# A change to a kernel

A Trainium2 kernel in raw Bass for eight cores. Each change is traced through the code before it is run; then its result is given, and at the end why.

## The inputs

From the reference program:

~~~python
kernel_name = 'mk_macaron_d1_jaxref_1024_dc22c5'
~~~

The reference program's inputs, by name, type and shape, before any split over the cores:

~~~text
L0_attn_x: float32 [2, 8192, 1024]
L0_attn_w_disp: float32 [1024, 256]
L0_attn_b_disp: float32 [256]
L0_attn_w_val: float32 [1024, 1024]
L0_attn_b_val: float32 [1024]
L0_attn_rel_pos_emb: float32 [32, 16]
L0_attn_w_state: float32 [16, 16]
L0_attn_b_state: float32 [16]
L0_attn_w_strain: float32 [16, 16]
L0_attn_b_strain: float32 [16]
L0_attn_w_state_i: float32 [16, 16]
L0_attn_w_state_j: float32 [16, 16]
L0_attn_w_pos: float32 [16, 16]
L0_attn_w_bond_out: float32 [16, 1]
L0_attn_b_bond_out: float32 [1]
L0_attn_w_damage: float32 [16, 16]
L0_attn_b_damage: float32 [16]
L0_attn_w_damage_out: float32 [16, 1]
L0_attn_b_damage_out: float32 [1]
L0_attn_w_cproj: float32 [1024, 1024]
L0_attn_b_cproj: float32 [1024]
L0_ffn_W1: float32 [1024, 4096]
L0_ffn_b1: float32 [4096]
L0_ffn_quantum_phases: float32 [4096]
L0_ffn_quantum_weights_real: float32 [4096]
L0_ffn_quantum_weights_imag: float32 [4096]
L0_ffn_W2: float32 [4096, 1024]
L0_ffn_b2: float32 [1024]
~~~

## The kernel

This version passes the check below. Parts that the changes do not touch are left out, as marked.

~~~python
import math
import numpy as np
import concourse.bass as bass
import concourse.mybir as mybir
from concourse.bass import AP
from concourse.bass_utils import run_bass_kernel_spmd
F32 = mybir.dt.float32
F32R = mybir.dt.float32r
AF = mybir.ActivationFunctionType
AL = mybir.AluOpType
AX = mybir.AxisListType
B, T, C = 2, 8192, 1024
NH, BD, HS, DELTA = 16, 16, 64, 32
DFF = 4096
NCORE = 8
TC = 2048
NCHUNK, CH = 4, 512
NJT, JT = 4, 128
HB, HALO = 64, 62
XS = HB + CH
QS = XS // 2
TCOL = HALO + CH
KC = C // 128
NU = 32
SLOT = 7 * 512
SROW = NH * 128
EPS = 1e-5
NEG = -1.0e30
TWOPI, PI, HPI = 2.0 * math.pi, math.pi, math.pi / 2.0
_CACHE = {}
class Marks:
    def __init__(self, nc, table, known):
        self.nc, self.table, self.known, self.sems, self.now = nc, table, known, {}, {}
    def sem(self, name):
        if name not in self.sems:
            self.sems[name] = self.nc.alloc_semaphore("s_" + name)
        return self.sems[name]
    def up(self, name, point=0, by=1):
        self.now[name] = self.now.get(name, 0) + by
        self.table[name, point] = self.now[name]
        return self.sem(name), by
    def dma(self, name, point=0):
        return self.up(name, point, 16)
    def at(self, name, point=0):
        return self.sem(name), self.table[name, point] if self.known else 1
    def last(self, name):
        return self.sem(name), self.now[name]
UNITS = ([("f1", 0, r) for r in range(4)] + [("f1", 1, r) for r in range(4)]
# ... lines 49 to 52 left out
B11, T3, B21, B22, T1, T2, T4 = range(7)
B12 = T3
def program(nc, M):
    up, dma, at = M.up, M.dma, M.at
    din = {}
    def DI(name, shape):
        din[name] = nc.dram_tensor(name, list(shape), F32, kind="ExternalInput")
        return din[name]
    xT = DI("xT", (C, 128 + TC))
# ... lines 62 to 66 left out
    for nm in ("bd_state", "bd_strain", "bd_damage", "bd_si", "bd_sj"):
        DI(nm, (128, 128))
    DI("master_bond", (128, 35))
    DI("master_dmg", (128, 35))
    DI("perm", (128, 256))
    DI("relpeT", (BD, DELTA))
    DI("wpos", (BD, 128))
    for nm in ("theta_t", "wreal_t", "wimag_t", "b1_t"):
        DI(nm, (128, 32))
    DI("b2_t", (128, 8))
    DI("bdisp_t", (128, 2))
    DI("bval_t", (128, 8))
    DI("bcproj_t", (128, 8))
    for nm in ("bstate_rep", "bstrain_rep", "bdmg_rep", "bdmgout_rep", "bbond_rep"):
        DI(nm, (128, 1))
    DI("iden", (128, 128))
    DI("invc", (NCHUNK, 128, TCOL - 31))
    DI("qmask", (128, HALO))
    DI("expmask", (128, 124))
    out_d = nc.dram_tensor("out", [C, TC], F32, kind="ExternalOutput")
    scratch = nc.dram_tensor("scratch", [NJT * 128 * SROW], F32, kind="Internal")
    sb = {}
    def SA(name, cols, parts=128):
        sb[name] = nc.alloc_sbuf_tensor(name, [parts, cols], F32)
        return sb[name].ap()
    x_b = SA("x_b", KC * XS)
# ... lines 93 to 95 left out
    mast_b = SA("mast_b", 35)
    mast_d = SA("mast_d", 35)
    perm_s = SA("perm_s", 256)
    iden_s = SA("iden_s", 128)
    bd_s = SA("bd_s", 5 * 128)
    ones_r = nc.alloc_sbuf_tensor("ones_r", [128, 128], F32R).ap()
    ones_f = SA("ones_f", 128)
    kq = SA("kq", 32)
    th = SA("th", 32)
    b1h = SA("b1h", 32)
    b2h = SA("b2h", 8)
    bdisps = SA("bdisps", 2)
    bvalc = SA("bvalc", 8)
    bcpcol = SA("bcpcol", 8)
    bstater = SA("bstater", 1)
    bstrainr = SA("bstrainr", 1)
    bdmgr = SA("bdmgr", 1)
    bdmgor = SA("bdmgor", 1)
    bbondr = SA("bbondr", 1)
    e_rep = SA("e_rep", 32)
    qmask_s = SA("qmask_s", HALO)
    expmask_s = SA("expmask_s", 124)
    tr_th, tr_wi, tr_s, tr_c, tr_m = (SA("tr%d" % i, 32) for i in range(5))
    wpos_s = SA("wpos_s", 128, parts=16)
    relpe_s = SA("relpe_s", 32, parts=16)
    lnt = SA("lnt", 3 * QS)
    sums = SA("sums", 64)
    ARENA = 32256
# ... lines 124 to 128 left out
    O_Q, O_LNB, O_H, O_SIN = 0, 4 * 4 * QS, 8064, 10368
    O_MEAN, O_RSTD = 13824, 13824 + XS
    O_S1, O_S5, O_U2, O_U3 = (14976 + i * QS for i in range(4))
    O_ACTS = (16128, 24192)
    O_PRE_B, O_PRE_D, O_ACT_B, O_ACT_D = 0, 2048, 4096, 6144
    O_DISP, O_SQ, O_INVC = 0, 2 * TCOL, 4 * TCOL
    O_WTM, O_WSH = (0, 2048), (4096, 6144)
    O_VAL, O_VALS, O_XN, O_SIG = 8192, 12288, 16384, 16384
    O_ATT, O_QB, O_PB, O_RB = 20992, 25088, 26236, 27384
    O_ST, O_EX, O_BV, O_WBL = 28532, (19456, 19968), 29680, (30704, 31216)
    O_EST = (28532, 18432, 29044, 18944)
    def ar(off, n):
        return arena[:, off:off + n]
    def ar_r(off, n):
        return arena_r[:, off:off + n]
    def grid(name, width, off, *dims):
        return AP(sb[name], off, [[width, 128]] + [list(d) for d in dims])
    def agrid(off, *dims):
        return grid("arena", ARENA, off, *dims)
    def agrid_r(off, *dims):
        return grid("arena_r", ARENA, off, *dims)
    ps = [nc.alloc_psum_tensor("ps%d" % i, [128, 512], F32).ap() for i in range(8)]
    def half_of(key):
        return QS if key[0] in ("a", "ln1", "ln2") and key[1] == 0 else CH // 2
    def x_off(key, kk):
        return kk * XS + (0 if half_of(key) == QS else HB)
    def x_of(key, kk):
        o = x_off(key, kk)
        return x_b[:, o:o + 2 * half_of(key)]
    def x_main(kk):
        return x_b[:, kk * XS + HB:(kk + 1) * XS]
    def xn_of(key, kk):
        o = O_XN + x_off(key, kk)
        return ar(o, 2 * half_of(key))
    def xn_main(kk):
        return ar(O_XN + kk * XS + HB, CH)
    def lnb(kk, which, n):
        return ar_r(O_LNB + kk * 2 * XS + which * XS, n)
    def slot_of(p, g):
        return (g + (NU if p[0] == "a" else 0)) % 3
    def set_of(p, g):
        if p[0] == "a":
            return 4 * ((g + 1) % 2)
        return 4 * (((g + 1) if g >= 28 and p[1] < NCHUNK - 1 else g) % 2)
    def before(p, g):
        return (p, g - 1) if g > 0 else (("b", p[1] - 1), NU - 1) if p[0] == "a" and p[1] else None
    def hidden(p, g):
        f, b, r = UNITS[g]
        return O_H + (r % 2) * 2 * XS
    def rhs(p, g, typ, kt):
        nh = half_of(p)
        f, b, r = UNITS[g]
        base = O_Q if f == "f1" else O_ACTS[b % 2]
        return ar(base + typ * 4 * QS + kt * nh, nh)
    def f1_index(b, r):
        return UNITS.index(("f1", b, r))
    def sh3(off, at0, n, shift=0):
        return agrid(off + at0 + shift, (TCOL, 2), (1, n))
    def halves(off):
        return agrid(off, (CH, 2), (1, CH))
    def val(j, lo, n):
        return ar(O_VAL + j * C + lo, n)
    def vals(j, lo, n):
        return ar(O_VALS + j * C + lo, n)
    def wblock(off, n):
        return wr[:, off:off + n]
    BD_STATE, BD_STRAIN, BD_DAMAGE, BD_SI, BD_SJ = (
        bd_s[:, i * 128:(i + 1) * 128] for i in range(5))
    QPR = ((BD_STATE, O_QB), (BD_STRAIN, O_PB), (BD_DAMAGE, O_RB))
    W_DISP = 3584
    W_VAL = [5632 + 512 * i for i in range(10)] + [512 * i for i in range(6)]
    W_CP = [2048, 3584, 4608, 5632, 6656, 7680, 8704, 9728]
    CONSTS = [
        (tr_th, "theta_t"), (kq, "wreal_t"), (tr_wi, "wimag_t"), (b1h, "b1_t"), (b2h, "b2_t"),
        (wpos_s, "wpos"), (relpe_s, "relpeT"), (bstrainr, "bstrain_rep"),
        (iden_s, "iden"), (perm_s, "perm"), (mast_b, "master_bond"), (mast_d, "master_dmg"),
        (BD_STATE, "bd_state"), (BD_STRAIN, "bd_strain"), (BD_DAMAGE, "bd_damage"),
        (BD_SI, "bd_si"), (BD_SJ, "bd_sj"),
        (bdisps, "bdisp_t"), (bvalc, "bval_t"), (bcpcol, "bcproj_t"), (bstater, "bstate_rep"),
        (bdmgr, "bdmg_rep"), (bdmgor, "bdmgout_rep"), (bbondr, "bbond_rep"),
        (qmask_s, "qmask"), (expmask_s, "expmask"),
    ]
    ORDER = (0, 2, 1, 3)
    VT = [(n, j) for n in range(2) for j in range(NJT)]
    VBANK = (0, 1, 3, 1, 3, 0, 2, 0)
    def val_steps(d):
        d0, first = (0, 16) if d < 16 else (16, 40)
        lo = min(24, -(-24 * (d - d0) // 15))
        hi = min(24, -(-24 * (d - d0 + 1) // 15))
        return [((first + k) // 8, (first + k) % 8) for k in range(lo, hi)]
    VAL_END = [max([d for d in range(DELTA) if (t, KC - 1) in val_steps(d)], default=-1)
               for t in range(8)]
    def cast_on_act(key, kk):
        return (key[0] == "ln1" and key[1] > 0) or (key[0] == "ln2" and kk < 6)
    def tensor_program(pe):
        def stats(key, kks, base):
            nh = half_of(key)
            for kk in kks:
                pe.wait_ge(*at("cast_a" if cast_on_act(key, kk) else "cast_d", (key, kk)))
                for half in range(2):
                    pe.matmul(ps[base + half][:, 0:nh], ones_r,
                              lnb(kk, 0, 2 * nh)[:, half * nh:(half + 1) * nh],
                              start=(kk == 0), stop=(kk == KC - 1))
                pe.wait_ge(*at("square", (key, kk)))
                for half in range(2):
                    mm = pe.matmul(ps[base + 2 + half][:, 0:nh], ones_r,
                                   lnb(kk, 1, 2 * nh)[:, half * nh:(half + 1) * nh],
                                   start=(kk == 0), stop=(kk == KC - 1))
                mm.then_inc(*up("sums", (key, kk)))
        def unit(p, g):
# ... lines 239 to 241 left out
            def product(a, typ, bank, opens, signal):
                for kt in range(4):
                    mm = pe.matmul(ps[bank][:, 0:nh], wr[:, w0 + a * 512 + kt * 128:
                                                         w0 + a * 512 + (kt + 1) * 128],
                                   rhs(p, g, typ, kt), start=(opens and kt == 0),
                                   stop=(kt == 3), skip_group_check=not opens)
                mm.then_inc(*up(signal, (p, g)))
            def activations(typ):
                if first:
                    ln = ("ln1" if p[0] == "a" else "ln3", p[1])
                    pe.wait_ge(*at("xn", (ln, typ)))
            pe.wait_ge(*at("w%d" % slot_of(p, g), (p, g)))
            if f == "f2":
                pe.wait_ge(*at("act_t", (p, f1_index(b, 3))))
            if p[0] == "a" and p[1] == 0 and g < 2:
                if g == 1:
                    pe.wait_ge(*at("stat_read", (("ln1", 0), 1)))
# ... lines 259 to 262 left out
            elif p[0] == "b" and g == 1:
                pe.wait_ge(*at("stat_read", (("ln3", p[1]), 1)))
            elif set_of(p, g) != set_of(p, g - 2):
# ... lines 266 to 268 left out
                else:
                    pe.wait_ge(*at("stat_read", (("ln1", p[1] + 1), 1)))
# ... lines 271 to 309 left out
        def estimates(c, j):
            if j >= 2:
                pe.wait_ge(*at("shifted", (c, j - 2)))
            else:
                pe.wait_ge(*at("logit", (c, 3)))
            for i in range(4):
                mm = pe.matmul(ps[j % 2][:, i * 128:(i + 1) * 128],
                               ar(O_EST[i] + j * 128, 128),
                               perm_s[:, (i // 2) * 128:(i // 2 + 1) * 128], start=True, stop=True)
            mm.then_inc(*up("est_mm", (c, j)))
        def turn(c, j, q):
            pe.wait_ge(*at("rd%d%d" % (j % 2, q), (c, j)))
            if (j, q) >= (0, 2):
                jj, qq = (j, q - 2) if q >= 2 else (j - 1, q + 2)
                pe.wait_ge(*at("wbl", (c, jj, qq)))
            for i in range(4):
                tr = pe.transpose(ps[2 + q % 2][:, i * 128:(i + 1) * 128],
                                  ar(O_WSH[j % 2] + (4 * q + i) * 128, 128), iden_s)
            tr.then_inc(*up("sh_t", (c, j, q)))
        def banded(c, j, q):
# ... lines 330 to 344 left out
            mm.then_inc(*up("band_mm", (c, j, q)))
        pe.wait_ge(*at("dve_setup"))
        stats(("ln1", 0), range(KC), 0)
        pe.wait_ge(*at("consts", "all"))
        pe.matmul(ps[7][:, 0:32], wpos_s, relpe_s, start=True, stop=True).then_inc(*up("epos_mm"))
        for c in range(NCHUNK):
            p, key = ("a", c), ("ln2", c)
# ... lines 352 to 457 left out
    def vector_program(v):
        def done(op):
            op.then_inc(*up("dve_step", "s"))
            v.wait_ge(*M.last("dve_step"))
        def combine_weights(p, g):
            w0 = slot_of(p, g) * SLOT
            def blk(i):
                return wr[:, w0 + i * 512:w0 + (i + 1) * 512]
            v.wait_ge(*at("w%d" % slot_of(p, g), (p, g)))
            done(v.tensor_add(blk(S1), blk(S3), blk(A22)))
            v.tensor_sub(blk(S3), blk(A11), blk(S3))
            done(v.tensor_sub(blk(S2), blk(S1), blk(A11)))
            v.tensor_sub(blk(S4), blk(A12), blk(S2)).then_inc(*up("s_done", (p, g)))
        def statistics(key, half, base):
            nh = half_of(key)
            mean, rstd = ar(O_MEAN + half * nh, nh), ar(O_RSTD + half * nh, nh)
            ta, tb = lnt[:, half * QS:half * QS + nh], lnt[:, 2 * QS:2 * QS + nh]
            v.wait_ge(*at("sums", (key, KC - 1)))
            done(v.tensor_copy(mean, ps[base + half][:, 0:nh]))
            done(v.tensor_mul(ta, mean, mean))
            op = v.scalar_tensor_tensor(ta, ps[base + 2 + half][:, 0:nh], EPS, ta, AL.add,
                                        AL.subtract)
            op.then_inc(*up("stat_read", (key, half)))
            v.wait_ge(*at("stat_read", (key, half)))
            v.wait_ge(*at("root", (key, half)))
            done(v.reciprocal(rstd, rstd))
            done(v.tensor_mul(tb, ta, rstd))
            done(v.tensor_mul(tb, tb, rstd))
            done(v.tensor_scalar(tb, tb, -0.5, 1.5, AL.mult, AL.add))
            done(v.tensor_mul(rstd, rstd, tb))
        def normalise(key, typ):
            nh, half, k0 = half_of(key), typ % 2, 4 * (typ // 2)
            q = agrid(O_Q + typ * 4 * QS, (nh, 4), (1, nh))
            src = q if key[0] == "ln1" else grid(
                "x_b", KC * XS, x_off(key, k0) + half * nh, (XS, 4), (1, nh))
            mean = agrid(O_MEAN + half * nh, (0, 4), (1, nh))
            rstd = agrid(O_RSTD + half * nh, (0, 4), (1, nh))
            done(v.tensor_sub(q, src, mean))
            v.tensor_mul(q, q, rstd).then_inc(*up("xn", (key, typ if typ != B12 else "b12")))
            v.wait_ge(*M.last("xn"))
        def combine_xn(key, typ):
            nh = half_of(key)
            def blk(t):
                return ar(O_Q + t * 4 * QS, 4 * nh)
            if typ == T1:
                op = v.tensor_sub(blk(T1), blk(B12), blk(B11))
            elif typ == T2:
                op = v.tensor_sub(blk(T2), blk(B22), blk(T1))
            elif typ == T3:
                op = v.tensor_sub(blk(T3), blk(B22), blk(B12))
            else:
                op = v.tensor_sub(blk(T4), blk(B21), blk(T2))
            op.then_inc(*up("xn", (key, typ)))
            v.wait_ge(*M.last("xn"))
        def ln_piece(key, i, base):
            if i == 0:
                statistics(key, 0, base)
                normalise(key, B11)
                statistics(key, 1, base)
            elif i == 1:
                normalise(key, B12)
                combine_xn(key, T1)
            elif i == 2:
                normalise(key, B22)
                combine_xn(key, T2)
                combine_xn(key, T3)
            else:
                normalise(key, B21)
                combine_xn(key, T4)
        def cast(key, kk):
            n = 2 * half_of(key)
            v.tensor_copy(lnb(kk, 0, n), x_of(key, kk)).then_inc(*up("cast_d", (key, kk)))
        def hidden_tail(p, g):
            f, b, r = UNITS[g]
            n, h = 2 * half_of(p), hidden(p, g)
            for i in range(2):
                m = 8 * b + r + 4 * i
                v.wait_ge(*at("sin", (p, g, i)))
                hv = ar(h + i * XS, n)
                v.scalar_tensor_tensor(hv, ar(O_SIN + i * XS, n), kq[:, m:m + 1], hv, AL.mult,
                                       AL.add).then_inc(*up("z", (p, g, i)))
        def combine_acts(p, g):
            f, b, r = UNITS[g]
            nh = half_of(p)
            def tile(t):
                return ar(O_ACTS[b % 2] + t * 4 * QS + r * nh, nh)
            v.wait_ge(*at("relu", (p, g, 1)))
            done(v.tensor_sub(tile(T1), tile(B12), tile(B11)))
            v.tensor_sub(tile(T3), tile(B22), tile(B12))
            done(v.tensor_sub(tile(T2), tile(B22), tile(T1)))
            v.tensor_sub(tile(T4), tile(B21), tile(T2)).then_inc(*up("act_t", (p, g)))
        def unit(p, g):
# ... lines 550 to 572 left out
            if f == "f1":
# ... lines 574 to 577 left out
                v.wait_ge(*at("p4", (p, g)))
                v.tensor_add(ar(h + XS, nh), u2, ps[s + 3][:, 0:nh]).then_inc(
                    *up("dve_out", (p, g)))
                return
            oa, ob = 2 * r, 2 * r + 1
            xa, xb = x_of(p, oa), x_of(p, ob)
            x11, x12, x21, x22 = xa[:, 0:nh], xa[:, nh:2 * nh], xb[:, 0:nh], xb[:, nh:2 * nh]
            def accumulate(x, src, o, last=True):
                if b == 0 and last:
                    return v.scalar_tensor_tensor(x, src, b2h[:, o:o + 1], x, AL.add, AL.add)
                return v.tensor_add(x, src, x)
            if b == 0 and p[0] == "a":
                for o in (oa, ob):
                    v.wait_ge(*at("xb%d" % o, p[1]))
            x1221 = grid("x_b", KC * XS, x_off(p, oa) + nh, (XS - nh, 2), (1, nh))
            op = v.tensor_add(x1221, agrid(O_U2, (0, 2), (1, nh)), x1221)
# ... lines 594 to 602 left out
        done(v.memset(ones_f, 1.0 / C))
        v.tensor_copy(ones_r, ones_f).then_inc(*up("dve_setup"))
        key = ("ln1", 0)
        for kk in range(KC):
            v.wait_ge(*at("xq%d" % (kk // 4), 0))
            v.tensor_copy(agrid_r(O_LNB + kk * 2 * XS, (QS, 2), (1, QS)),
                          agrid(O_Q + (kk // 4) * 8 * QS + (kk % 4) * QS, (4 * QS, 2), (1, QS))
                          ).then_inc(*up("cast_d", (key, kk)))
        v.wait_ge(*at("consts", "all"))
# ... lines 612 to 616 left out
        for c in range(NCHUNK):
# ... lines 618 to 624 left out
            for half in range(2):
                statistics(key, half, 4)
            for kk in range(KC):
                done(v.tensor_sub(xn_of(key, kk), x_of(key, kk), ar(O_MEAN, 2 * nh)))
                v.tensor_mul(xn_of(key, kk), xn_of(key, kk), ar(O_RSTD, 2 * nh)).then_inc(
                    *up("xn2", (c, kk)))
            v.wait_ge(*at("sums", (key, KC - 1)))
            if c == 0:
                for mi in range(2):
                    v.wait_ge(*at("disp_mm", ("h", mi)))
                    v.tensor_scalar_add(ar(O_DISP + mi * TCOL, HALO), ps[2 + mi][:, 0:HALO],
                                        bdisps[:, mi:mi + 1]).then_inc(
                        *up("disp_done", ("h", mi)))
            for mi in range(2):
# ... lines 639 to 744 left out
            def attended(j):
                for half in range(2):
                    v.wait_ge(*at("band_mm", (c, j, 2 * half + 1)))
                    v.tensor_add(
                        agrid(O_ATT + half * 4 * CH + j * 128, (CH, 4), (1, 128)),
                        ps[4 + (j % 2) * 2 + half].rearrange("p (k t) -> p k t", k=4),
                        bvalc[:, half * 4:(half + 1) * 4][:, :, None].broadcast_to([128, 4, 128])
                    ).then_inc(*up("att", (c, j, half)))
# ... lines 753 to 774 left out
    def scalar_program(a):
        def square(key, kk, src):
            n = 2 * half_of(key)
            dst = lnb(kk, 1, n)
            if key[0] == "ln1":
                nh = n // 2
                dst = agrid_r(O_LNB + kk * 2 * XS + XS, (nh, 2), (1, nh))
            a.activation(dst, src, AF.Square).then_inc(*up("square", (key, kk)))
        def roots(key):
            nh = half_of(key)
            for half in range(2):
                a.wait_ge(*at("stat_read", (key, half)))
                a.activation(ar(O_RSTD + half * nh, nh), lnt[:, half * QS:half * QS + nh],
                             AF.Sqrt).then_inc(*up("root", (key, half)))
        def q_tile(key, kk):
            nh = half_of(key)
            return agrid(O_Q + (kk // 4) * 8 * QS + (kk % 4) * nh, (4 * QS, 2), (1, nh))
        def ln_in(key, kk):
            if key[0] == "ln1":
                nh = half_of(key)
                a.wait_ge(*at("xq%d" % (kk // 4), key[1]))
                a.copy(agrid_r(O_LNB + kk * 2 * XS, (nh, 2), (1, nh)),
                       q_tile(key, kk)).then_inc(*up("cast_a", (key, kk)))
                square(key, kk, q_tile(key, kk))
            else:
# ... lines 800 to 804 left out
        def unit(p, g):
# ... lines 806 to 822 left out
            if tail:
                ph = half_of(prev[0])
                for i in range(2):
                    m = 8 * pb + pr + 4 * i
                    a.wait_ge(*at("z", (*prev, i)))
                    a.activation(agrid(O_ACTS[pb % 2] + i * 8 * QS + pr * ph, (4 * QS, 2), (1, ph)),
                                 agrid(h + i * XS, (ph, 2), (1, ph)), AF.Relu,
                                 bias=b1h[:, m:m + 1], scale=0.5).then_inc(*up("relu", (*prev, i)))
            a.wait_ge(*at("p5", (p, g)))
            if prev is not None:
                a.wait_ge(*at("c22", prev))
            a.copy(ar(O_S5, nh), ps[s + 2][:, 0:nh]).then_inc(*up("snap5", (p, g)))
            if f == "f1":
                a.wait_ge(*at("p2", (p, g)))
                a.copy(ar(hidden(p, g), nh), ps[s][:, 0:nh]).then_inc(*up("c11", (p, g)))
        for kk in range(KC):
            a.wait_ge(*at("xq%d" % (kk // 4), 0))
            square(("ln1", 0), kk, q_tile(("ln1", 0), kk))
        roots(("ln1", 0))
        for i, (dst, src) in enumerate(((tr_s, tr_s), (tr_c, tr_c))):
            a.wait_ge(*at("trig_arg", i))
            a.activation(dst, src, AF.Sin).then_inc(*up("trig", i))
        a.wait_ge(*at("trig_done"))
        for c in range(NCHUNK):
# ... lines 847 to 866 left out
            def val_out(t):
                n, j = VT[t]
                a.wait_ge(*at("val_mm", (c, t)))
                a.copy(val(j, n * 512, 512), ps[VBANK[t]]).then_inc(*up("val_out", (c, t)))
            def bond_out(i):
                a.wait_ge(*at("logit_mm", (c, 15 if i % 2 == 0 else 31)))
                a.activation(ar(O_EST[i], CH), ps[i], AF.Identity,
                             bias=bbondr).then_inc(*up("bond_out", (c, i)))
# ... lines 875 to 926 left out
    def sync_program(sp):
        def load_unit(p, g):
            f, b, r = UNITS[g]
            if p[0] == "b" and g < 3:
                sp.wait_ge(*at("cp_mm", (p[1], (0, 2, 6)[g])))
            elif g >= 3:
                sp.wait_ge(*at("p4", (p, g - 3)))
            elif p[1] > 0:
                sp.wait_ge(*at("p4", (("b", p[1] - 1), 29 + g)))
            s = slot_of(p, g)
            sp.dma_start(wblock(s * SLOT, 2048), (w1u if f == "f1" else w2u)[4 * b + r]).then_inc(
                *dma("w%d" % s, (p, g)))
        def load_wval(c, i):
            n, kk = i // 8, i % 8
            sp.dma_start(wblock(W_VAL[i], 512),
                         wval[kk * 128:(kk + 1) * 128, n * 512:(n + 1) * 512]).then_inc(
                *dma("wv%d" % i, c))
        def load_wcp(c, mo):
            sp.dma_start(wblock(W_CP[mo], 1024), wcpre[mo]).then_inc(*dma("wcp%d" % mo, c))
        for g in range(3):
            load_unit(("a", 0), g)
        for dst, key in CONSTS:
            sp.dma_start(dst, din[key].ap()).then_inc(*dma("consts", "all"))
        for c in range(NCHUNK):
            p = ("a", c)
            for g in range(3 if c == 0 else 0, NU):
                load_unit(p, g)
            sp.wait_ge(*at("p4", (p, 29)))
            sp.dma_start(wblock(W_DISP, 2048), wdispT.ap()).then_inc(*dma("wdisp", c))
            for i in range(16):
                if i == 3:
                    sp.wait_ge(*at("p4", (p, 30)))
                elif i == 10:
                    sp.wait_ge(*at("p4", (p, 31)))
# ... lines 961 to 992 left out
            def scr_out(j):
                sp.wait_ge(*at("w_norm", (c, j)))
                sp.dma_start(AP(scratch, j * 128 * SROW, [[SROW, 128], [1, SROW]]),
                             ar(O_WTM[j % 2], SROW)).then_inc(*dma("wr%d" % j, c))
            def scr_in(j):
                sp.wait_ge(*at("wr%d" % j, c))
                for q in range(4):
                    if j >= 2:
                        sp.wait_ge(*at("sh_t", (c, j - 2, q)))
                    sp.dma_start(ar(O_WSH[j % 2] + q * 512, 512),
                                 AP(scratch, j * 128 * SROW + q * 512,
                                    [[64 * SROW, 2], [SROW - 1, 64], [1, 512]])).then_inc(
                        *dma("rd%d%d" % (j % 2, q), (c, j)))
# ... lines 1006 to 1015 left out
    def gpsimd_program(g):
        def done(op):
            op.then_inc(*up("pool_step", "s"))
            g.wait_ge(*M.last("pool_step"))
        def range_reduce(buf):
            for _ in range(7):
                done(g.tensor_scalar(tr_m, buf, PI, -TWOPI, AL.is_gt, AL.mult))
                done(g.tensor_add(buf, buf, tr_m))
                done(g.tensor_scalar(tr_m, buf, -PI, TWOPI, AL.is_lt, AL.mult))
                done(g.tensor_add(buf, buf, tr_m))
        def load_q(c):
            nh = half_of(("ln1", c))
            t0 = 128 + c * CH - (HB if c == 0 else 0)
            for typ in (B11, B12, B21, B22):
                g.dma_start(agrid(O_Q + typ * 4 * QS, (nh, 4), (1, nh)),
                            AP(xT, (typ // 2) * 512 * (128 + TC) + t0 + (typ % 2) * nh,
                               [[128 + TC, 128], [128 * (128 + TC), 4], [1, nh]])).then_inc(
                    *dma("xq%d" % (typ // 2), c))
        load_q(0)
        for kk in range(KC):
            g.dma_start(x_of(("a", 0), kk), xT[kk * 128:(kk + 1) * 128, 128 - HB:128 + CH]
                        ).then_inc(*dma("xb%d" % kk, 0))
        g.wait_ge(*at("consts", "all"))
        done(g.tensor_copy(tr_s, tr_th))
        range_reduce(tr_s)
        g.tensor_scalar_add(tr_c, tr_th, HPI).then_inc(*up("trig_arg", 0))
        g.wait_ge(*at("trig_arg", 0))
        range_reduce(tr_c)
        done(g.tensor_scalar_mul(th, b1h, 0.1))
        g.tensor_add(th, th, tr_th).then_inc(*up("trig_arg", 1))
        g.wait_ge(*at("trig_arg", 1))
        range_reduce(th)
# ... lines 1048 to 1084 left out
def build_nc():
    if "nc" not in _CACHE:
        table = {}
        for known in (False, True):
            nc = bass.Bass("TRN2", target_bir_lowering=False)
            program(nc, Marks(nc, table, known))
        _CACHE["nc"] = nc
    return _CACHE["nc"]
def kernel(**inputs):
    ii = {k: np.asarray(v) for k, v in inputs.items()}
    x = ii["L0_attn_x"]
    def blockdiag(w):
        bd = np.zeros((128, 128), np.float32)
        for h in range(8):
            bd[h * BD:(h + 1) * BD, h * BD:(h + 1) * BD] = w
        return bd
    def units(w, halves):
        u = np.empty((16, 128, 4, 4, 128), np.float32)
        for i in range(16):
            (ca, cb), (ra, rb) = halves(i)
            for q, (col, rows) in enumerate(((ca, ra), (ca, rb), (cb, rb), (cb, ra))):
                for kt in range(4):
                    u[i, :, q, kt, :] = w[rows[kt] * 128:(rows[kt] + 1) * 128,
                                          col * 128:(col + 1) * 128]
        return u.reshape(16, 128, 2048)
    def w1_halves(i):
        b, r = i // 4, i % 4
        return (8 * b + r, 8 * b + 4 + r), (range(4), range(4, 8))
    def w2_halves(i):
        b, r = i // 4, i % 4
        return (2 * r, 2 * r + 1), (range(8 * b, 8 * b + 4), range(8 * b + 4, 8 * b + 8))
    def master(wout):
        m = np.zeros((128, 35), np.float32)
        for h in range(8):
            for k in range(BD):
                m[h * 16 + k, h * 4 + 3] = wout[k, 0]
        return m
    rows = np.arange(128)
    group, head, dd = rows // 32, rows % 32 // 4, rows % 4
    perm = np.zeros((128, 256), np.float32)
    for half in range(2):
# ... lines 1126 to 1128 left out
    for kk in range(KC):
        wdispT[:, kk * 256:(kk + 1) * 256] = wd[kk * 128:(kk + 1) * 128, :]
    common = {
# ... lines 1132 to 1138 left out
        "bd_state": blockdiag(ii["L0_attn_w_state"]),
# ... lines 1140 to 1143 left out
        "master_bond": master(ii["L0_attn_w_bond_out"]),
        "master_dmg": master(ii["L0_attn_w_damage_out"]),
        "perm": perm,
        "relpeT": np.ascontiguousarray(ii["L0_attn_rel_pos_emb"].T),
        "wpos": np.tile(ii["L0_attn_w_pos"], (1, 8)),
        "theta_t": np.ascontiguousarray(ii["L0_ffn_quantum_phases"].reshape(32, 128).T),
        "wreal_t": np.ascontiguousarray(
            ii["L0_ffn_quantum_weights_real"].reshape(32, 128).T),
        "wimag_t": np.ascontiguousarray(
            ii["L0_ffn_quantum_weights_imag"].reshape(32, 128).T),
        "b1_t": np.ascontiguousarray(ii["L0_ffn_b1"].reshape(32, 128).T),
        "b2_t": np.ascontiguousarray(ii["L0_ffn_b2"].reshape(8, 128).T),
        "bdisp_t": np.ascontiguousarray(ii["L0_attn_b_disp"].reshape(2, 128).T),
        "bval_t": np.ascontiguousarray(ii["L0_attn_b_val"].reshape(8, 128).T),
        "bcproj_t": np.ascontiguousarray(ii["L0_attn_b_cproj"].reshape(8, 128).T),
        "bstate_rep": np.tile(ii["L0_attn_b_state"], 8).reshape(128, 1),
        "bstrain_rep": np.tile(ii["L0_attn_b_strain"], 8).reshape(128, 1),
        "bdmg_rep": np.tile(ii["L0_attn_b_damage"], 8).reshape(128, 1),
        "bdmgout_rep": np.broadcast_to(
            ii["L0_attn_b_damage_out"].reshape(1, 1), (128, 1)),
        "bbond_rep": np.broadcast_to(
            ii["L0_attn_b_bond_out"].reshape(1, 1), (128, 1)),
        "iden": np.eye(128, dtype=np.float32),
    }
    common = {k: np.ascontiguousarray(v, dtype=np.float32) for k, v in common.items()}
    in_maps = []
    for core in range(NCORE):
# ... lines 1171 to 1179 left out
        qm = np.ones((128, HALO), np.float32)
        em = np.zeros((128, 124), np.float32)
# ... lines 1182 to 1193 left out
        m["qmask"] = qm
        m["expmask"] = em
# ... lines 1196 to 1205 left out
~~~

## The check

Each version is built for the chip and then run in the instruction-level simulator with its race detector on. The run must end, and the outputs must be finite and agree with the reference within bounds. A version can fail by a data race, a semaphore race, a deadlock, NaN or inf, wrong values, a read of memory that it has not written, or a refusal by the build. The simulator fills memory that was never written with NaN and refuses most reads of bytes that still belong to an earlier tile.

## Change 1, to the kernel above

~~~diff
--- before.py
+++ after.py
@@ -27,6 +27,15 @@
 EPS = 1e-5
 NEG = -1.0e30
 TWOPI, PI, HPI = 2.0 * math.pi, math.pi, math.pi / 2.0
+PACK = {}
+for _name, _cols in (("theta", 32), ("wreal", 32), ("wimag", 32), ("b1", 32), ("b2", 8),
+                     ("wpos", 128), ("relpe", 32), ("bstrain", 1), ("iden", 128), ("perm", 256),
+                     ("mast_b", 35), ("mast_d", 35), ("bd_state", 128), ("bd_strain", 128),
+                     ("bd_damage", 128), ("bd_si", 128), ("bd_sj", 128), ("bdisp", 2),
+                     ("bval", 8), ("bcproj", 8), ("bstate", 1), ("bdmg", 1), ("bdmgout", 1),
+                     ("bbond", 1), ("qmask", HALO), ("expmask", 124)):
+    PACK[_name] = (sum(n for _, n in PACK.values()), _cols)
+NPACK = sum(n for _, n in PACK.values())
 _CACHE = {}
 class Marks:
     def __init__(self, nc, table, known):
@@ -64,25 +73,8 @@
     wval = DI("wval", (C, C))
     wcpre = DI("wcpre", (KC, 128, KC * 128))
     wdispT = DI("wdispT", (128, KC * 256))
-    for nm in ("bd_state", "bd_strain", "bd_damage", "bd_si", "bd_sj"):
-        DI(nm, (128, 128))
-    DI("master_bond", (128, 35))
-    DI("master_dmg", (128, 35))
-    DI("perm", (128, 256))
-    DI("relpeT", (BD, DELTA))
-    DI("wpos", (BD, 128))
-    for nm in ("theta_t", "wreal_t", "wimag_t", "b1_t"):
-        DI(nm, (128, 32))
-    DI("b2_t", (128, 8))
-    DI("bdisp_t", (128, 2))
-    DI("bval_t", (128, 8))
-    DI("bcproj_t", (128, 8))
-    for nm in ("bstate_rep", "bstrain_rep", "bdmg_rep", "bdmgout_rep", "bbond_rep"):
-        DI(nm, (128, 1))
-    DI("iden", (128, 128))
+    DI("cpack", (128, NPACK))
     DI("invc", (NCHUNK, 128, TCOL - 31))
-    DI("qmask", (128, HALO))
-    DI("expmask", (128, 124))
     out_d = nc.dram_tensor("out", [C, TC], F32, kind="ExternalOutput")
     scratch = nc.dram_tensor("scratch", [NJT * 128 * SROW], F32, kind="Internal")
     sb = {}
@@ -93,31 +85,24 @@
     wr = SA("wr", 3 * SLOT)
     vcarry = SA("vcarry", C, parts=64)
     carry = SA("carry", 3 * 2 * HALO)
-    mast_b = SA("mast_b", 35)
-    mast_d = SA("mast_d", 35)
-    perm_s = SA("perm_s", 256)
-    iden_s = SA("iden_s", 128)
-    bd_s = SA("bd_s", 5 * 128)
+    cpack_s = SA("cpack_s", NPACK)
+    def const(name, parts=128):
+        return cpack_s[0:parts, PACK[name][0]:PACK[name][0] + PACK[name][1]]
+    mast_b, mast_d, perm_s, iden_s = map(const, ("mast_b", "mast_d", "perm", "iden"))
+    BD_STATE, BD_STRAIN, BD_DAMAGE, BD_SI, BD_SJ = map(
+        const, ("bd_state", "bd_strain", "bd_damage", "bd_si", "bd_sj"))
+    tr_th, kq, tr_wi, b1h, b2h = map(const, ("theta", "wreal", "wimag", "b1", "b2"))
+    bdisps, bvalc, bcpcol = map(const, ("bdisp", "bval", "bcproj"))
+    bstater, bstrainr, bdmgr, bdmgor, bbondr = map(
+        const, ("bstate", "bstrain", "bdmg", "bdmgout", "bbond"))
+    qmask_s, expmask_s = const("qmask"), const("expmask")
+    wpos_s, relpe_s = const("wpos", 16), const("relpe", 16)
     ones_r = nc.alloc_sbuf_tensor("ones_r", [128, 128], F32R).ap()
     ones_f = SA("ones_f", 128)
-    kq = SA("kq", 32)
     th = SA("th", 32)
-    b1h = SA("b1h", 32)
-    b2h = SA("b2h", 8)
-    bdisps = SA("bdisps", 2)
-    bvalc = SA("bvalc", 8)
-    bcpcol = SA("bcpcol", 8)
-    bstater = SA("bstater", 1)
-    bstrainr = SA("bstrainr", 1)
-    bdmgr = SA("bdmgr", 1)
-    bdmgor = SA("bdmgor", 1)
-    bbondr = SA("bbondr", 1)
     e_rep = SA("e_rep", 32)
-    qmask_s = SA("qmask_s", HALO)
-    expmask_s = SA("expmask_s", 124)
-    tr_th, tr_wi, tr_s, tr_c, tr_m = (SA("tr%d" % i, 32) for i in range(5))
-    wpos_s = SA("wpos_s", 128, parts=16)
-    relpe_s = SA("relpe_s", 32, parts=16)
+    tr_s, tr_c, tr_m = (SA("tr%d" % i, 32) for i in range(3))
+    warm = SA("warm", 2)
     lnt = SA("lnt", 3 * QS)
     sums = SA("sums", 64)
     ARENA = 32256
@@ -192,22 +177,10 @@
         return ar(O_VALS + j * C + lo, n)
     def wblock(off, n):
         return wr[:, off:off + n]
-    BD_STATE, BD_STRAIN, BD_DAMAGE, BD_SI, BD_SJ = (
-        bd_s[:, i * 128:(i + 1) * 128] for i in range(5))
     QPR = ((BD_STATE, O_QB), (BD_STRAIN, O_PB), (BD_DAMAGE, O_RB))
     W_DISP = 3584
     W_VAL = [5632 + 512 * i for i in range(10)] + [512 * i for i in range(6)]
     W_CP = [2048, 3584, 4608, 5632, 6656, 7680, 8704, 9728]
-    CONSTS = [
-        (tr_th, "theta_t"), (kq, "wreal_t"), (tr_wi, "wimag_t"), (b1h, "b1_t"), (b2h, "b2_t"),
-        (wpos_s, "wpos"), (relpe_s, "relpeT"), (bstrainr, "bstrain_rep"),
-        (iden_s, "iden"), (perm_s, "perm"), (mast_b, "master_bond"), (mast_d, "master_dmg"),
-        (BD_STATE, "bd_state"), (BD_STRAIN, "bd_strain"), (BD_DAMAGE, "bd_damage"),
-        (BD_SI, "bd_si"), (BD_SJ, "bd_sj"),
-        (bdisps, "bdisp_t"), (bvalc, "bval_t"), (bcpcol, "bcproj_t"), (bstater, "bstate_rep"),
-        (bdmgr, "bdmg_rep"), (bdmgor, "bdmgout_rep"), (bbondr, "bbond_rep"),
-        (qmask_s, "qmask"), (expmask_s, "expmask"),
-    ]
     ORDER = (0, 2, 1, 3)
     VT = [(n, j) for n in range(2) for j in range(NJT)]
     VBANK = (0, 1, 3, 1, 3, 0, 2, 0)
@@ -218,8 +191,10 @@
         return [((first + k) // 8, (first + k) % 8) for k in range(lo, hi)]
     VAL_END = [max([d for d in range(DELTA) if (t, KC - 1) in val_steps(d)], default=-1)
                for t in range(8)]
+    def in_place(key):
+        return key[0] == "ln1" and key[1] > 0
     def cast_on_act(key, kk):
-        return (key[0] == "ln1" and key[1] > 0) or (key[0] == "ln2" and kk < 6)
+        return in_place(key) or (key[0] == "ln2" and kk < 6)
     def tensor_program(pe):
         def stats(key, kks, base):
             nh = half_of(key)
@@ -255,19 +230,19 @@
                 pe.wait_ge(*at("act_t", (p, f1_index(b, 3))))
             if p[0] == "a" and p[1] == 0 and g < 2:
                 if g == 1:
-                    pe.wait_ge(*at("stat_read", (("ln1", 0), 1)))
+                    pe.wait_ge(*at("var", (("ln1", 0), 1)))
             elif p[0] == "a" and g < 2:
                 pe.wait_ge(*at("dve_out", (("b", p[1] - 1), 30 + g)))
             elif p[0] == "b" and g == 0:
                 pe.wait_ge(*at("x_att", (p[1], KC - 1)))
             elif p[0] == "b" and g == 1:
-                pe.wait_ge(*at("stat_read", (("ln3", p[1]), 1)))
+                pe.wait_ge(*at("var", (("ln3", p[1]), 1)))
             elif set_of(p, g) != set_of(p, g - 2):
                 if g == 28:
                     pe.wait_ge(*at("dve_out", (p, 27)))
                     pe.wait_ge(*at("snap5", (p, 27)))
                 else:
-                    pe.wait_ge(*at("stat_read", (("ln1", p[1] + 1), 1)))
+                    pe.wait_ge(*at("var", (("ln1", p[1] + 1), 1)))
             else:
                 pe.wait_ge(*at("dve_out", (p, g - 2)))
                 if UNITS[g - 2][0] == "f1":
@@ -345,7 +320,7 @@
             mm.then_inc(*up("band_mm", (c, j, q)))
         pe.wait_ge(*at("dve_setup"))
         stats(("ln1", 0), range(KC), 0)
-        pe.wait_ge(*at("consts", "all"))
+        pe.wait_ge(*at("consts"))
         pe.matmul(ps[7][:, 0:32], wpos_s, relpe_s, start=True, stop=True).then_inc(*up("epos_mm"))
         for c in range(NCHUNK):
             p, key = ("a", c), ("ln2", c)
@@ -468,31 +443,34 @@
             v.tensor_sub(blk(S3), blk(A11), blk(S3))
             done(v.tensor_sub(blk(S2), blk(S1), blk(A11)))
             v.tensor_sub(blk(S4), blk(A12), blk(S2)).then_inc(*up("s_done", (p, g)))
-        def statistics(key, half, base):
+        def moments(key, half, base):
             nh = half_of(key)
-            mean, rstd = ar(O_MEAN + half * nh, nh), ar(O_RSTD + half * nh, nh)
-            ta, tb = lnt[:, half * QS:half * QS + nh], lnt[:, 2 * QS:2 * QS + nh]
+            mean, ta = ar(O_MEAN + half * nh, nh), lnt[:, half * QS:half * QS + nh]
             v.wait_ge(*at("sums", (key, KC - 1)))
             done(v.tensor_copy(mean, ps[base + half][:, 0:nh]))
             done(v.tensor_mul(ta, mean, mean))
-            op = v.scalar_tensor_tensor(ta, ps[base + 2 + half][:, 0:nh], EPS, ta, AL.add,
-                                        AL.subtract)
-            op.then_inc(*up("stat_read", (key, half)))
-            v.wait_ge(*at("stat_read", (key, half)))
+            v.scalar_tensor_tensor(ta, ps[base + 2 + half][:, 0:nh], EPS, ta, AL.add,
+                                   AL.subtract).then_inc(*up("var", (key, half)))
+        def root(key, half):
+            nh = half_of(key)
+            rstd, ta = ar(O_RSTD + half * nh, nh), lnt[:, half * QS:half * QS + nh]
+            tb = lnt[:, 2 * QS:2 * QS + nh]
             v.wait_ge(*at("root", (key, half)))
-            done(v.reciprocal(rstd, rstd))
-            done(v.tensor_mul(tb, ta, rstd))
-            done(v.tensor_mul(tb, tb, rstd))
-            done(v.tensor_scalar(tb, tb, -0.5, 1.5, AL.mult, AL.add))
-            done(v.tensor_mul(rstd, rstd, tb))
-        def normalise(key, typ):
-            nh, half, k0 = half_of(key), typ % 2, 4 * (typ // 2)
-            q = agrid(O_Q + typ * 4 * QS, (nh, 4), (1, nh))
-            src = q if key[0] == "ln1" else grid(
-                "x_b", KC * XS, x_off(key, k0) + half * nh, (XS, 4), (1, nh))
-            mean = agrid(O_MEAN + half * nh, (0, 4), (1, nh))
-            rstd = agrid(O_RSTD + half * nh, (0, 4), (1, nh))
+            done(v.tensor_mul(tb, rstd, rstd))
+            done(v.scalar_tensor_tensor(tb, tb, -0.5, ta, AL.mult, AL.mult))
+            done(v.scalar_tensor_tensor(rstd, tb, 1.5, rstd, AL.add, AL.mult))
+        def quarter(key, typ, row):
+            nh = half_of(key)
+            return (agrid(O_Q + typ * 4 * QS, (nh, 4), (1, nh)),
+                    agrid(row + (typ % 2) * nh, (0, 4), (1, nh)))
+        def centre(key, typ):
+            nh = half_of(key)
+            q, mean = quarter(key, typ, O_MEAN)
+            src = q if in_place(key) else grid(
+                "x_b", KC * XS, x_off(key, 4 * (typ // 2)) + (typ % 2) * nh, (XS, 4), (1, nh))
             done(v.tensor_sub(q, src, mean))
+        def scale(key, typ):
+            q, rstd = quarter(key, typ, O_RSTD)
             v.tensor_mul(q, q, rstd).then_inc(*up("xn", (key, typ if typ != B12 else "b12")))
             v.wait_ge(*M.last("xn"))
         def combine_xn(key, typ):
@@ -511,18 +489,24 @@
             v.wait_ge(*M.last("xn"))
         def ln_piece(key, i, base):
             if i == 0:
-                statistics(key, 0, base)
-                normalise(key, B11)
-                statistics(key, 1, base)
+                moments(key, 0, base)
+                centre(key, B11)
+                root(key, 0)
+                scale(key, B11)
+                moments(key, 1, base)
             elif i == 1:
-                normalise(key, B12)
+                centre(key, B12)
+                root(key, 1)
+                scale(key, B12)
                 combine_xn(key, T1)
             elif i == 2:
-                normalise(key, B22)
+                centre(key, B22)
+                scale(key, B22)
                 combine_xn(key, T2)
                 combine_xn(key, T3)
             else:
-                normalise(key, B21)
+                centre(key, B21)
+                scale(key, B21)
                 combine_xn(key, T4)
         def cast(key, kk):
             n = 2 * half_of(key)
@@ -586,7 +570,7 @@
                 if b == 0 and last:
                     return v.scalar_tensor_tensor(x, src, b2h[:, o:o + 1], x, AL.add, AL.add)
                 return v.tensor_add(x, src, x)
-            if b == 0 and p[0] == "a":
+            if b == 0 and p[0] == "a" and p[1] > 0:
                 for o in (oa, ob):
                     v.wait_ge(*at("xb%d" % o, p[1]))
             x1221 = grid("x_b", KC * XS, x_off(p, oa) + nh, (XS - nh, 2), (1, nh))
@@ -600,15 +584,14 @@
             accumulate(x12, ps[s + 2][:, 0:nh], oa)
             v.wait_ge(*at("p4", (p, g)))
             accumulate(x21, ps[s + 3][:, 0:nh], ob).then_inc(*up("dve_out", (p, g)))
+        v.memset(warm[:, 0:1], 1.0)
         done(v.memset(ones_f, 1.0 / C))
         v.tensor_copy(ones_r, ones_f).then_inc(*up("dve_setup"))
         key = ("ln1", 0)
         for kk in range(KC):
-            v.wait_ge(*at("xq%d" % (kk // 4), 0))
-            v.tensor_copy(agrid_r(O_LNB + kk * 2 * XS, (QS, 2), (1, QS)),
-                          agrid(O_Q + (kk // 4) * 8 * QS + (kk % 4) * QS, (4 * QS, 2), (1, QS))
-                          ).then_inc(*up("cast_d", (key, kk)))
-        v.wait_ge(*at("consts", "all"))
+            v.wait_ge(*at("x0_%d" % kk))
+            cast(key, kk)
+        v.wait_ge(*at("consts"))
         v.wait_ge(*at("epos_mm"))
         v.tensor_scalar_add(e_rep, ps[7][:, 0:32], bstrainr)
         combine_weights(("a", 0), 0)
@@ -623,9 +606,12 @@
                 v.wait_ge(*at("dve_out", (p, NU - 1)))
                 cast(key, kk)
             for half in range(2):
-                statistics(key, half, 4)
+                moments(key, half, 4)
             for kk in range(KC):
                 done(v.tensor_sub(xn_of(key, kk), x_of(key, kk), ar(O_MEAN, 2 * nh)))
+                if kk == 0:
+                    for half in range(2):
+                        root(key, half)
                 v.tensor_mul(xn_of(key, kk), xn_of(key, kk), ar(O_RSTD, 2 * nh)).then_inc(
                     *up("xn2", (c, kk)))
             v.wait_ge(*at("sums", (key, KC - 1)))
@@ -776,16 +762,20 @@
         def square(key, kk, src):
             n = 2 * half_of(key)
             dst = lnb(kk, 1, n)
-            if key[0] == "ln1":
+            if in_place(key):
                 nh = n // 2
                 dst = agrid_r(O_LNB + kk * 2 * XS + XS, (nh, 2), (1, nh))
             a.activation(dst, src, AF.Square).then_inc(*up("square", (key, kk)))
         def roots(key):
             nh = half_of(key)
+            a.activation(warm[:, 1:2], warm[:, 0:1], AF.Ln)
             for half in range(2):
-                a.wait_ge(*at("stat_read", (key, half)))
-                a.activation(ar(O_RSTD + half * nh, nh), lnt[:, half * QS:half * QS + nh],
-                             AF.Sqrt).then_inc(*up("root", (key, half)))
+                r = ar(O_RSTD + half * nh, nh)
+                a.wait_ge(*at("var", (key, half)))
+                a.activation(r, lnt[:, half * QS:half * QS + nh], AF.Ln).then_inc(
+                    *up("ln", (key, half)))
+                a.wait_ge(*at("ln", (key, half)))
+                a.activation(r, r, AF.Exp, scale=-0.5).then_inc(*up("root", (key, half)))
         def q_tile(key, kk):
             nh = half_of(key)
             return agrid(O_Q + (kk // 4) * 8 * QS + (kk % 4) * nh, (4 * QS, 2), (1, nh))
@@ -835,9 +825,10 @@
             if f == "f1":
                 a.wait_ge(*at("p2", (p, g)))
                 a.copy(ar(hidden(p, g), nh), ps[s][:, 0:nh]).then_inc(*up("c11", (p, g)))
+        a.wait_ge(*at("dve_setup"))
         for kk in range(KC):
-            a.wait_ge(*at("xq%d" % (kk // 4), 0))
-            square(("ln1", 0), kk, q_tile(("ln1", 0), kk))
+            a.wait_ge(*at("x0_%d" % kk))
+            square(("ln1", 0), kk, x_of(("ln1", 0), kk))
         roots(("ln1", 0))
         for i, (dst, src) in enumerate(((tr_s, tr_s), (tr_c, tr_c))):
             a.wait_ge(*at("trig_arg", i))
@@ -943,10 +934,13 @@
                 *dma("wv%d" % i, c))
         def load_wcp(c, mo):
             sp.dma_start(wblock(W_CP[mo], 1024), wcpre[mo]).then_inc(*dma("wcp%d" % mo, c))
+        for kk in range(KC):
+            sp.dma_start(x_of(("a", 0), kk), xT[kk * 128:(kk + 1) * 128, 128 - HB:128 + CH]
+                         ).then_inc(*dma("x0_%d" % kk))
+            if kk == 3:
+                sp.dma_start(cpack_s, din["cpack"].ap()).then_inc(*dma("consts"))
         for g in range(3):
             load_unit(("a", 0), g)
-        for dst, key in CONSTS:
-            sp.dma_start(dst, din[key].ap()).then_inc(*dma("consts", "all"))
         for c in range(NCHUNK):
             p = ("a", c)
             for g in range(3 if c == 0 else 0, NU):
@@ -999,10 +993,11 @@
                 for q in range(4):
                     if j >= 2:
                         sp.wait_ge(*at("sh_t", (c, j - 2, q)))
-                    sp.dma_start(ar(O_WSH[j % 2] + q * 512, 512),
-                                 AP(scratch, j * 128 * SROW + q * 512,
-                                    [[64 * SROW, 2], [SROW - 1, 64], [1, 512]])).then_inc(
-                        *dma("rd%d%d" % (j % 2, q), (c, j)))
+                    for b in range(2):
+                        sp.dma_start(ar(O_WSH[j % 2] + q * 512, 512)[b * 64:(b + 1) * 64],
+                                     AP(scratch, (2 * j + b) * 64 * SROW + q * 512,
+                                        [[SROW - 1, 64], [1, 512]])).then_inc(
+                            *dma("rd%d%d" % (j % 2, q), (c, j)))
             scr_out(0)
             scr_out(1)
             scr_in(0)
@@ -1024,18 +1019,13 @@
                 done(g.tensor_scalar(tr_m, buf, -PI, TWOPI, AL.is_lt, AL.mult))
                 done(g.tensor_add(buf, buf, tr_m))
         def load_q(c):
-            nh = half_of(("ln1", c))
-            t0 = 128 + c * CH - (HB if c == 0 else 0)
+            nh, t0 = CH // 2, 128 + c * CH
             for typ in (B11, B12, B21, B22):
                 g.dma_start(agrid(O_Q + typ * 4 * QS, (nh, 4), (1, nh)),
                             AP(xT, (typ // 2) * 512 * (128 + TC) + t0 + (typ % 2) * nh,
                                [[128 + TC, 128], [128 * (128 + TC), 4], [1, nh]])).then_inc(
                     *dma("xq%d" % (typ // 2), c))
-        load_q(0)
-        for kk in range(KC):
-            g.dma_start(x_of(("a", 0), kk), xT[kk * 128:(kk + 1) * 128, 128 - HB:128 + CH]
-                        ).then_inc(*dma("xb%d" % kk, 0))
-        g.wait_ge(*at("consts", "all"))
+        g.wait_ge(*at("consts"))
         done(g.tensor_copy(tr_s, tr_th))
         range_reduce(tr_s)
         g.tensor_scalar_add(tr_c, tr_th, HPI).then_inc(*up("trig_arg", 0))
@@ -1136,35 +1126,36 @@
             ii["L0_attn_w_cproj"].reshape(KC, 128, KC, 128).transpose(2, 1, 0, 3)
             .reshape(KC, 128, KC * 128)),
         "wdispT": wdispT,
+    }
+    small = {
         "bd_state": blockdiag(ii["L0_attn_w_state"]),
         "bd_strain": blockdiag(ii["L0_attn_w_strain"]),
         "bd_damage": blockdiag(ii["L0_attn_w_damage"]),
         "bd_si": blockdiag(ii["L0_attn_w_state_i"]),
         "bd_sj": blockdiag(ii["L0_attn_w_state_j"]),
-        "master_bond": master(ii["L0_attn_w_bond_out"]),
-        "master_dmg": master(ii["L0_attn_w_damage_out"]),
+        "mast_b": master(ii["L0_attn_w_bond_out"]),
+        "mast_d": master(ii["L0_attn_w_damage_out"]),
         "perm": perm,
-        "relpeT": np.ascontiguousarray(ii["L0_attn_rel_pos_emb"].T),
+        "relpe": ii["L0_attn_rel_pos_emb"].T,
         "wpos": np.tile(ii["L0_attn_w_pos"], (1, 8)),
-        "theta_t": np.ascontiguousarray(ii["L0_ffn_quantum_phases"].reshape(32, 128).T),
-        "wreal_t": np.ascontiguousarray(
-            ii["L0_ffn_quantum_weights_real"].reshape(32, 128).T),
-        "wimag_t": np.ascontiguousarray(
-            ii["L0_ffn_quantum_weights_imag"].reshape(32, 128).T),
-        "b1_t": np.ascontiguousarray(ii["L0_ffn_b1"].reshape(32, 128).T),
-        "b2_t": np.ascontiguousarray(ii["L0_ffn_b2"].reshape(8, 128).T),
-        "bdisp_t": np.ascontiguousarray(ii["L0_attn_b_disp"].reshape(2, 128).T),
-        "bval_t": np.ascontiguousarray(ii["L0_attn_b_val"].reshape(8, 128).T),
-        "bcproj_t": np.ascontiguousarray(ii["L0_attn_b_cproj"].reshape(8, 128).T),
-        "bstate_rep": np.tile(ii["L0_attn_b_state"], 8).reshape(128, 1),
-        "bstrain_rep": np.tile(ii["L0_attn_b_strain"], 8).reshape(128, 1),
-        "bdmg_rep": np.tile(ii["L0_attn_b_damage"], 8).reshape(128, 1),
-        "bdmgout_rep": np.broadcast_to(
-            ii["L0_attn_b_damage_out"].reshape(1, 1), (128, 1)),
-        "bbond_rep": np.broadcast_to(
-            ii["L0_attn_b_bond_out"].reshape(1, 1), (128, 1)),
+        "theta": ii["L0_ffn_quantum_phases"].reshape(32, 128).T,
+        "wreal": ii["L0_ffn_quantum_weights_real"].reshape(32, 128).T,
+        "wimag": ii["L0_ffn_quantum_weights_imag"].reshape(32, 128).T,
+        "b1": ii["L0_ffn_b1"].reshape(32, 128).T,
+        "b2": ii["L0_ffn_b2"].reshape(8, 128).T,
+        "bdisp": ii["L0_attn_b_disp"].reshape(2, 128).T,
+        "bval": ii["L0_attn_b_val"].reshape(8, 128).T,
+        "bcproj": ii["L0_attn_b_cproj"].reshape(8, 128).T,
+        "bstate": np.tile(ii["L0_attn_b_state"], 8).reshape(128, 1),
+        "bstrain": np.tile(ii["L0_attn_b_strain"], 8).reshape(128, 1),
+        "bdmg": np.tile(ii["L0_attn_b_damage"], 8).reshape(128, 1),
+        "bdmgout": np.broadcast_to(ii["L0_attn_b_damage_out"].reshape(1, 1), (128, 1)),
+        "bbond": np.broadcast_to(ii["L0_attn_b_bond_out"].reshape(1, 1), (128, 1)),
         "iden": np.eye(128, dtype=np.float32),
     }
+    pack = np.zeros((128, NPACK), np.float32)
+    for name, w in small.items():
+        pack[0:w.shape[0], PACK[name][0]:PACK[name][0] + PACK[name][1]] = w
     common = {k: np.ascontiguousarray(v, dtype=np.float32) for k, v in common.items()}
     in_maps = []
     for core in range(NCORE):
@@ -1191,8 +1182,9 @@
             cnt = np.clip(tok + 1, 1, DELTA).astype(np.float32)
             cnt[tok < 0] = DELTA
             inv[0, :, :] = 1.0 / cnt[None, :]
-        m["qmask"] = qm
-        m["expmask"] = em
+        m["cpack"] = pack.copy()
+        m["cpack"][:, PACK["qmask"][0]:PACK["qmask"][0] + HALO] = qm
+        m["cpack"][:, PACK["expmask"][0]:PACK["expmask"][0] + 124] = em
         m["invc"] = np.ascontiguousarray(inv)
         in_maps.append(m)
     nc = build_nc()
~~~

### Trace

**1. Hunks in order.**
- `PACK`, `NPACK`: a table of column offsets at module level.
- 26 constant inputs become one `cpack`. 26 SBUF constants become slices of `cpack_s`. `warm` (2 columns) is new.
- `CONSTS`, `bd_s` and the separate constant tensors go. `in_place(key)` is new.
- PE waits: `stat_read` becomes `var`, and `("consts","all")` becomes `consts`.
- `statistics` splits into `moments` and `root`. `normalise` splits into `centre` and `scale`. `ln_piece` is reordered.
- The xb wait is skipped for chunk 0. `warm` gets a memset. The first casts read x_b behind `x0_kk`.
- The ln2 loop calls `root` after its first subtraction.
- ACT: `Sqrt` becomes `Ln` then `Exp`, with a warm-up `Ln`. The first squares read x_b.
- SP: loads x into `x0_kk`, and one `cpack`. `scr_in` uses two DMAs per quarter.
- gpsimd: `load_q(0)` and the chunk 0 x loads go.
- Host: builds `pack`.

**2. The table.** `PACK[_name] = (sum(n for _, n in PACK.values()), _cols)` evaluates the right side before inserting, so theta starts at 0, wreal at 32, wimag at 64, b1 at 96, b2 at 128, wpos at 136 and relpe at 264. The last entry, expmask, starts at 1475 and ends at 1599. The removed columns are 70+256+128+640+64+8+2+8+8+5+62+124+64+128+32 = 1599, so SBUF grows by only the two `warm` columns before allocation padding.

**3. Pack contents.** Does every slice get its data? `small` holds the 24 names other than qmask and expmask, and those two are filled per core on `pack.copy()`. `wpos` is (16,128) and `relpe` (16,32). They land in partitions 0-15 through `pack[0:w.shape[0], ...]`, and `const("wpos", 16)` reads exactly those. The rest of those columns is zero from `np.zeros`, so the DMA leaves no unwritten byte.

**4. Constant waits.** `dma("consts")` records point 0 with value 16, and `at("consts")` asks for point 0. PE waits on it before `wpos_s`, DVE before `bstrainr`, gpsimd before `tr_th`. ACT reaches constants only after `trig_arg`, which gpsimd raises after its own `consts` wait. One DMA makes one full 16, so no partial count can satisfy the wait. The left-out lines cannot be searched for old names.

**5. The first x load.** SP writes `x_of(("a",0),kk)`, that is columns kk*576 to kk*576+575 from xT columns 64 to 639. DVE waits `x0_%d` for each kk and casts; ACT waits the same semaphore and squares. For ("ln1",0), `half_of` gives 288 and `x_off` adds 0, so kk=0 covers 0-575, kk=3 1728-2303 and kk=7 4032-4607. `lnb(kk,0,576)` is contiguous, as the removed (QS,2),(1,QS) pattern was. `cast_on_act` is false for chunk 0, so PE waits `cast_d`, which `cast` raises.

Does dropping the xb wait in the chunk 0 f2 units expose x_b? DVE does those additions and has itself waited for all eight `x0_kk`. ACT's square reads precede `sums(KC-1)`, because PE waits every `square` first and DVE then waits `sums`. Closed.

**6. `warm`.** `v.memset(warm[:, 0:1], 1.0)` carries no semaphore. The next two DVE instructions are the memset of ones_f and the copy raising `dve_setup`; ACT waits `dve_setup` before anything. The Trainium skill states that VectorE's queue is strict FIFO and that the next op not held back starts after the pipe empties, while warning that a following DVE read may still be stale. Here the reader is ACT, and between the memset and the signal stand a second memset, its waited semaphore and a copy. The signal therefore follows the write. `warm[:,1:2]` has no reader, and only ACT writes it.

**7. `moments` and `root`.** Half 0 puts the mean at O_MEAN and `ta` in lnt columns 0-287. The PSUM-reading `scalar_tensor_tensor` has one PSUM tensor and one SBUF tensor; it raises `var`. ACT waits `var`, writes Ln into rstd, waits `ln`, applies Exp with scale -0.5 and raises `root`. That gives ta^-0.5.

DVE then forms r², (r²·-0.5)·ta, and (that+1.5)·r: a correct Newton step. Each carries `done`, so no stale same-engine read remains. DVE no longer waits for its own `var`; does `root` read `ta` unsettled? It first waits `root`, which follows ACT's wait on `var`. For an all-zero halo column ta is EPS, so Ln has a positive argument.

**8. Reuse of `ta`, rstd and PSUM.** The next key overwrites `ta` after both `root` calls of this key, in pieces 0 and 1 or at kk=0 of ln2. Each follows ACT's Exp, hence its Ln read. `tb` at 2*QS is shared by halves, but every use ends in `done`. rstd occupies 14400-14975, short of O_S1 at 14976. ACT overwrites it after `var`, issued behind DVE's older rstd readers on a FIFO engine. PE reuses stat banks after `var(...,1)`, raised by the last DVE reader of those banks; half 0 was read earlier.

**9. Earlier `centre`.** It now writes Q before DVE waits for ACT's root. Is a reader of Q exposed? For ln1 at c>0, ACT's copy and square read the quarters; PE waits all of them before `sums(KC-1)`, and `moments` waits that. The chunk 0 quarter has no DMA left writing it. B11 reads x_b blocks 0-3 half 0; B12 0-3 half 1; B22 4-7 half 1; B21 4-7 half 0. These match the mean rows chosen by `typ % 2`.

The T1 block at 4608 overlaps lnb, but is written after all sums. In ln2, the kk=0 subtraction writes 16384-16959 over old activations; the casts had waited `dve_out(p, NU - 1)`, which follows the products that read them. Closed on the printed lines.

**10. Deadlock.** In piece 0 DVE raises var 0, waits root 0, then raises var 1. ACT finishes Exp 0 before it waits var 1. In ln2 DVE raises both before waiting. At startup SP issues its loads with no wait, DVE raises `dve_setup` first, ACT squares, and PE stats follow before epos. No cycle appears. The `unit` and tail lines on ACT are partly left out; the printed `roots` keeps its wait points.

**11. `scr_in`.** The old base j*128*SROW with block step 64*SROW equals (2j+b)*64*SROW. For j=0, b=1 that is row 64; for j=3, b=1 row 448. The destinations are partitions 0-63 and 64-127. The two DMAs add 32 to `rd`, and `up` leaves the table at the final count, so `turn` waits 32 for (0,0) and 64 for (0,2).

The Trainium skill warns about waits below the full sum of DMAs sharing a semaphore. Here the awaited value includes both, and the loads of a block j >= 2 are issued only after `sh_t(c, j - 2, q)`, itself after PE's wait. No later increment can fill in.

**12. Forecast.** No printed line yields a fault. The riskiest new access is `centre` writing Q ahead of ACT's root; `v.wait_ge(*at("sums", (key, KC - 1)))` closes it. Remaining doubt lies in left-out lines that may use old names. A pass is expected.

Verdict before the run: it passes the check (chance of passing: 84 in 100).

### Result

The version passed the check.

## Why change 1 passed

A near version produced NaN or inf:

~~~text
NonfiniteError: dt.float32@warm_set:[[1, 128], [1, 1]]_acted has 128 nan elements, 100%
~~~

From that version to this one:

~~~diff
--- before.py
+++ after.py
@@ -103,5 +103,5 @@
     e_rep = SA("e_rep", 32)
     tr_s, tr_c, tr_m = (SA("tr%d" % i, 32) for i in range(3))
-    warm = SA("warm", 1)
+    warm = SA("warm", 2)
     lnt = SA("lnt", 3 * QS)
     sums = SA("sums", 64)
@@ -585,5 +585,5 @@
             v.wait_ge(*at("p4", (p, g)))
             accumulate(x21, ps[s + 3][:, 0:nh], ob).then_inc(*up("dve_out", (p, g)))
-        v.memset(warm, 1.0)
+        v.memset(warm[:, 0:1], 1.0)
         done(v.memset(ones_f, 1.0 / C))
         v.tensor_copy(ones_r, ones_f).then_inc(*up("dve_setup"))
@@ -769,5 +769,5 @@
         def roots(key):
             nh = half_of(key)
-            a.activation(warm, warm, AF.Ln)
+            a.activation(warm[:, 1:2], warm[:, 0:1], AF.Ln)
             for half in range(2):
                 r = ar(O_RSTD + half * nh, nh)
~~~

The easiest place to break was the added warm-up activation. `roots` runs once per LayerNorm key, so `a.activation(warm[:, 1:2], warm[:, 0:1], AF.Ln)` executes many times on the same two columns. It holds because input and output are separate: column 0 receives 1.0 once from `v.memset(warm[:, 0:1], 1.0)` and is never written again, and column 1 receives ln(1) = 0 and has no printed reader. ACT's `a.wait_ge(*at("dve_setup"))` puts the memset before the first read.

The near version wrote `a.activation(warm, warm, AF.Ln)` on one column. By arithmetic from the code, the first call turns 1 into 0, the second turns 0 into minus infinity, and a third would take the logarithm of a negative value, which is NaN. The message reports `warm_set:[[1, 128], [1, 1]]_acted` with 128 NaN elements, 100%: one column, every partition. It does not say which call; the third is likely, unless a stricter Ln gives NaN sooner. The rule comes from the code: a warm-up activation repeated in place feeds its own result back.

The real statistics are safe separately: `var` precedes Ln, `ln` precedes Exp, and `root` precedes the Newton step.

The trace in hindsight. The forecast was right. Step 6 covered the decisive buffer: it found that column 1 has no reader and only ACT writes it, and that `dve_setup` orders the memset first. It did not say that the call repeats, or that column 0 therefore keeps 1.0, which is what the near version lost. Step 12 ranked `centre` as riskiest instead; its `sums` wait does hold.

Step 11 recounts: two DMAs of 16 give 32 for (0,0) and 64 for (0,2). Step 2's total of 1599 also recounts. Step 6 has one false clause: it says that a next VectorE op that is not held back starts after the pipe empties, whereas the Trainium skill, on its page "VectorE: DVE Perf Modes", says that such an op starts earlier. The step's conclusion rests on the FIFO queue and the waited second memset instead, and the pass agrees with it.

Steps 4, 9 and 10 leaned partly on left-out lines. The pass settles for the simulator the doubt about old names there; the chip was not run.

To carry over. When a dummy activation is added inside a helper that runs repeatedly, apply the function to its own result for each call: if input and output share bytes, Ln starting from 1 leaves its domain within a few calls.
